# A change to a kernel

A Trainium2 kernel in raw Bass. Each change is traced through the code before it is run; then its result is given, and at the end why.

## The inputs

From the reference program:

~~~python
kernel_name = 'mk_cond_resid_d1_seqx_r4_b29770'
_drawn_inputs = setup_inputs
def setup_inputs(seed: int=0):
    np.random.seed(seed)
    _w = jnp.asarray
    def _rec_inputs():
        import jax
        import jax.numpy as jnp
        _rk = jax.random.key(seed)
        x = -0.000125 + 0.9999 * jax.random.normal(jax.random.fold_in(_rk, 1), (8, 256, 256), jnp.float32)
        _lenS = 256 - jax.random.randint(jax.random.fold_in(_rk, 7), (8,), 0, max(1, 256 // 4) + 1, jnp.int32)
        _lenS2 = 256 - jax.random.randint(jax.random.fold_in(_rk, 8), (8,), 0, max(1, 256 // 4) + 1, jnp.int32)
        cond_1024 = -0.00493535 + 1.00056 * jax.random.normal(jax.random.fold_in(_rk, 11), (8, 256), jnp.float32)
        return (x, cond_1024)
    x, cond_1024 = _rec_inputs()
    def _L0_cond_setup():
        import jax, jax.numpy as jnp
        import numpy as np
        def _lstm(x, h0, Wx, Wh, b):
            H = h0.shape[1]
            xW = jnp.einsum('ntd,dk->ntk', x, Wx) + b
            c0 = jnp.zeros_like(h0)
            def step(carry, xw_t):
                prev_h, prev_c = carry
                a = xw_t + prev_h @ Wh
                i = jax.nn.sigmoid(a[:, :H])
                f = jax.nn.sigmoid(a[:, H:2 * H])
                o = jax.nn.sigmoid(a[:, 2 * H:3 * H])
                g = jnp.tanh(a[:, 3 * H:])
                next_c = f * prev_c + i * g
                next_h = o * jnp.tanh(next_c)
                return ((next_h, next_c), next_h)
            _, hs = jax.lax.scan(step, (h0, c0), jnp.swapaxes(xW, 0, 1))
            return jnp.swapaxes(hs, 0, 1)
        key = jax.random.key(seed)
        k_x, k_h0, k_wx, k_wh = jax.random.split(key, 4)
        N, T, D, H = (64, 128, 256, 256)
        x = jax.random.normal(k_x, (N, T, D), dtype=jnp.float32)
        h0 = jax.random.normal(k_h0, (N, H), dtype=jnp.float32)
        Wx = jax.random.normal(k_wx, (D, 4 * H), dtype=jnp.float32) / jnp.sqrt(jnp.float32(D))
        Wh = jax.random.normal(k_wh, (H, 4 * H), dtype=jnp.float32) / jnp.sqrt(jnp.float32(H))
        b = jnp.zeros((4 * H,), dtype=jnp.float32)
        return {'x': x, 'h0': h0, 'Wx': Wx, 'Wh': Wh, 'b': b}
    _L0_cond_all = _L0_cond_setup()
    _L0_cond_in = {k: v for k, v in _L0_cond_all.items() if k in ('Wx', 'Wh', 'b')}
    del _L0_cond_all
    return {'x': x, 'cond_1024': cond_1024, 'L0_cond_Wx': _L0_cond_in['Wx'], 'L0_cond_Wh': _L0_cond_in['Wh'], 'L0_cond_b': _L0_cond_in['b']}
def setup_inputs(seed=0):
    import zlib
    import numpy as np
    out = dict(_drawn_inputs(seed))
    spreads = {'L0_cond_b': (0.0, 0.1)}
    factors = {'cond_1024': 4.727}
    for name, (base, spread) in spreads.items():
        noise = np.random.default_rng([zlib.crc32(name.encode()), seed]).standard_normal(out[name].shape)
        drawn = base * np.exp(spread * noise) if base else spread * noise
        out[name] = jnp.asarray(drawn.astype(out[name].dtype))
    for name, factor in factors.items():
        out[name] = (out[name] * factor).astype(out[name].dtype)
    return out
~~~

## The kernel

This version passes the check below.

~~~python
from contextlib import ExitStack
import concourse.bass as bass
from concourse import mybir
F32 = mybir.dt.float32
ALU = mybir.AluOpType
ACT = mybir.ActivationFunctionType
def lstm_residual_kernel(nc, x, cond, Wx, Wh, b, out):
    N, T, D = x.shape
    HID = cond.shape[1]
    P = 128
    U = 32
    NJ = P // U
    NC = HID // P
    NM = 4 * NC
    I, F, O, G = range(4)
    BLOCK = P // N
    NBLK = T // BLOCK
    IFG = 3 * N
    STEP = NM * N
    assert D == HID and NC == 2 and T % BLOCK == 0
    AT = {I: 0, F: N, G: 2 * N}
    PARTS = [slice(0, IFG), slice(IFG, 2 * IFG), slice(2 * IFG, STEP)]
    H0_AT, B_AT = NC * P, NC * P + NC * N
    GAIN = {I: 2.0, F: 2.0, O: 2.0, G: 4.0}
    x_blocks = x.rearrange("n (k t) d -> k t n d", t=BLOCK)
    out_blocks = out.rearrange("n (k t) d -> k t n d", t=BLOCK)
    with ExitStack() as ctx:
        def sb(name, shape, dt=F32):
            return ctx.enter_context(nc.sbuf_tensor(name, shape, dt))
        def pb(name):
            return ctx.enter_context(nc.psum_tensor(name, [P, 512], F32))
        def sem(name):
            return ctx.enter_context(nc.semaphore(name))
        wx = sb("wx", [P, NC, 4 * HID])
        wh = sb("wh", [P, NC, 4 * HID])
        b_in = sb("b_in", [NM, P])
        bias = sb("bias", [P, NM])
        ident = sb("ident", [P, P])
        x_all = sb("x_all", [P, NBLK, D])
        cond_in = sb("cond_in", [N, HID])
        xT = [sb(f"xT{i}", [P, NC, P]) for i in range(2)]
        xproj = [sb(f"xproj{i}", [P, BLOCK, STEP]) for i in range(2)]
        h0T = sb("h0T", [P, NC, N])
        hist = [sb(f"hist{i}", [P, NC, BLOCK, N]) for i in range(2)]
        gates = sb("gates", [P, 2, NC, 4 * N])
        tanh_o = sb("tanh_o", [P, NC, N])
        products = sb("products", [P, NC, 2 * N])
        tanh_c = sb("tanh_c", [P, NC, N])
        gates_ps = [[pb(f"gates_ps{k}{part}") for part in range(3)] for k in range(2)]
        proj_ps = pb("proj_ps")
        turn_ps = pb("turn_ps")
        def c_ps(t, c):
            return gates_ps[t % 2][c][:, IFG:IFG + N]
        wx_loaded = [sem(f"wx_loaded{c}") for c in range(NC)]
        wh_loaded = sem("wh_loaded")
        b_loaded = sem("b_loaded")
        cond_loaded = sem("cond_loaded")
        x_loaded = [sem(f"x_loaded{i}") for i in range(3)]
        y_stored = sem("y_stored")
        ident_set = sem("ident_set")
        c_zeroed = sem("c_zeroed")
        bias_set = sem("bias_set")
        wh_scaled = sem("wh_scaled")
        x_turned = sem("x_turned")
        xT_ready = sem("xT_ready")
        h0_ready = sem("h0_ready")
        proj_done = sem("proj_done")
        xproj_ready = sem("xproj_ready")
        ifg_done = [sem(f"ifg_done{c}") for c in range(NC)]
        o_done = sem("o_done")
        tanh_done = [sem(f"tanh_done{c}") for c in range(NC)]
        products_done = [sem(f"products_done{c}") for c in range(NC)]
        c_ready = [sem(f"c_ready{c}") for c in range(NC)]
        c_kept = sem("c_kept")
        tanh_c_done = [sem(f"tanh_c_done{c}") for c in range(NC)]
        h_ready = [sem(f"h_ready{c}") for c in range(NC)]
        h_turned = sem("h_turned")
        y_ready = sem("y_ready")
        def x_is_loaded(engine, k):
            if k < 2:
                engine.wait_ge(x_loaded[k], 16)
            else:
                engine.wait_ge(x_loaded[2], 16 * (NBLK - 2))
        def piece_at(k, s):
            i = s + 2
            return (k + 1, i // NC, i % NC) if i < BLOCK else (k + 2, (i - BLOCK) // NC, i % NC)
        block = ctx.enter_context(nc.Block())
        @block.sync
        def _(sp):
            sp.dma_start(x_all[:, 0, :], x_blocks[0]).then_inc(x_loaded[0], 16)
            sp.dma_start(cond_in[:, :], cond[:, :]).then_inc(cond_loaded, 16)
            sp.dma_start(b_in[:, :], b.rearrange("(m p) -> m p", p=P)).then_inc(b_loaded, 16)
            sp.dma_start(x_all[:, 1, :], x_blocks[1]).then_inc(x_loaded[1], 16)
            sp.dma_start(wh[:, 1, :], Wh[P:2 * P, :]).then_inc(wh_loaded, 16)
            for k in range(2, NBLK):
                sp.dma_start(x_all[:, k, :], x_blocks[k]).then_inc(x_loaded[2], 16)
            for k in range(NBLK):
                sp.wait_ge(y_ready, k + 1)
                sp.dma_start(out_blocks[k], x_all[:, k, :]).then_inc(y_stored, 16)
            sp.wait_ge(y_stored, 16 * NBLK)
        @block.gpsimd
        def _(pool):
            nc.gpsimd.memset(ident[:, :], 0.0).then_inc(ident_set, 1)
            pool.wait_ge(ident_set, 1)
            nc.gpsimd.affine_select(out=ident[:, :], in_=ident[:, :], compare_op=ALU.not_equal, fill=1.0,
                                    base=0, pattern=[[-1, P]], channel_multiplier=1).then_inc(ident_set, 1)
        @block.scalar
        def _(act):
            for c in range(NC):
                act.dma_start(wx[:, c, :], Wx[P * c:P * (c + 1), :]).then_inc(wx_loaded[c], 16)
            act.dma_start(wh[:, 0, :], Wh[0:P, :]).then_inc(wh_loaded, 16)
            for t in range(T):
                for c in range(NC):
                    act.wait_ge(ifg_done[c], t + 1)
                    nc.scalar.activation(gates[:, t % 2, c, 0:IFG], gates_ps[t % 2][c][:, 0:IFG], ACT.Tanh, scale=0.25
                                         ).then_inc(tanh_done[c], 1)
                act.wait_ge(o_done, t + 1)
                nc.scalar.activation(tanh_o[:, :, :].rearrange("p c n -> p (c n)"), gates_ps[t % 2][2][:, 0:NC * N],
                                     ACT.Tanh, scale=0.25)
                for c in range(NC):
                    act.wait_ge(c_ready[c], t + 1)
                    nc.scalar.activation(tanh_c[:, c, :], c_ps(t, c), ACT.Tanh, scale=0.5).then_inc(tanh_c_done[c], 1)
        @block.vector
        def _(dve):
            def copy_xT(k):
                dve.wait_ge(x_turned, k + 1)
                nc.vector.tensor_copy(xT[k % 2][:, :, :].rearrange("p c r -> p (c r)"), turn_ps[:, 0:NC * P]
                                      ).then_inc(xT_ready, 1)
            def copy_proj(kb, m, ps):
                q, c = divmod(m, NC)
                at = 2 * IFG + N * c if q == O else IFG * c + AT[q]
                dve.wait_ge(proj_done, NM * kb + m + 1)
                nc.vector.tensor_scalar(xproj[kb % 2][:, :, at:at + N], ps[:, 0:P].rearrange("p (t n) -> p t n", n=N),
                                        GAIN[q], bias[:, m:m + 1], ALU.mult, ALU.add).then_inc(xproj_ready, 1)
            def add_x(k):
                dve.wait_ge(h_turned, k + 1)
                nc.vector.scalar_tensor_tensor(out=x_all[:, k, :], in0=turn_ps[:, NC * P:2 * NC * P], scalar=0.5,
                                               in1=x_all[:, k, :], op0=ALU.mult, op1=ALU.add).then_inc(y_ready, 1)
            def add_up(c, to):
                return nc.vector.scalar_tensor_tensor(out=to, in0=products[:, c, N:2 * N], scalar=0.5,
                                                      in1=products[:, c, 0:N], op0=ALU.mult, op1=ALU.add)
            def step(k, s):
                t = BLOCK * k + s
                def multiply(c):
                    g = gates[:, t % 2, c, :]
                    dve.wait_ge(tanh_done[c], t + 1)
                    nc.vector.scalar_tensor_tensor(out=products[:, c, :], in0=g[:, 0:2 * N], scalar=1.0,
                                                   in1=g[:, 2 * N:4 * N], op0=ALU.add, op1=ALU.mult
                                                   ).then_inc(products_done[c], 1)
                def new_c(c):
                    dve.wait_ge(products_done[c], t + 1)
                    add_up(c, c_ps(t, c)).then_inc(c_ready[c], 1)
                def keep_c(c):
                    add_up(c, gates[:, (t + 1) % 2, c, 3 * N:4 * N]).then_inc(c_kept, 1)
                def hidden(c):
                    dve.wait_ge(tanh_c_done[c], t + 1)
                    nc.vector.scalar_tensor_tensor(out=hist[k % 2][:, c, s, :], in0=tanh_o[:, c, :], scalar=1.0,
                                                   in1=tanh_c[:, c, :], op0=ALU.add, op1=ALU.mult
                                                   ).then_inc(h_ready[c], 1)
                multiply(0)
                new_c(0)
                multiply(1)
                keep_c(0)
                new_c(1)
                hidden(0)
                keep_c(1)
                hidden(1)
            nc.vector.memset(gates[:, 0, :, 3 * N:4 * N], 0.0).then_inc(c_zeroed, 1)
            copy_xT(0)
            nc.vector.tensor_scalar(h0T[:, :, :].rearrange("p c n -> p (c n)"), turn_ps[:, H0_AT:H0_AT + NC * N],
                                    2.0, None, ALU.mult).then_inc(h0_ready, 1)
            nc.vector.tensor_scalar(bias[:, 0:NC * G], turn_ps[:, B_AT:B_AT + NC * G], GAIN[I], None, ALU.mult
                                    ).then_inc(bias_set, 1)
            nc.vector.tensor_scalar(bias[:, NC * G:NM], turn_ps[:, B_AT + NC * G:B_AT + NM], GAIN[G], None, ALU.mult
                                    ).then_inc(bias_set, 1)
            dve.wait_ge(bias_set, 2)
            first_ps = [proj_ps, *gates_ps[0], *gates_ps[1], turn_ps]
            for m in range(NM):
                copy_proj(0, m, first_ps[m])
            dve.wait_ge(wh_loaded, 16 * NC)
            nc.vector.tensor_scalar(wh[:, :, G * HID:4 * HID], wh[:, :, G * HID:4 * HID], 2.0, None, ALU.mult
                                    ).then_inc(wh_scaled, 1)
            copy_xT(1)
            copy_proj(1, 0, proj_ps)
            dve.wait_ge(c_zeroed, 1)
            for k in range(NBLK):
                for s in range(BLOCK):
                    step(k, s)
                    if s % 2 == 1:
                        kb, m, c = piece_at(k, s)
                        if kb < NBLK:
                            copy_proj(kb, m, proj_ps)
                    if s == 4 and k >= 1:
                        add_x(k - 1)
                    if s == 10 and k + 2 < NBLK:
                        copy_xT(k + 2)
            add_x(NBLK - 1)
        @block.tensor
        def _(pe):
            def turn_x(k):
                x_is_loaded(pe, k)
                for c in range(NC):
                    last = nc.tensor.transpose(turn_ps[:, P * c:P * (c + 1)], x_all[:, k, P * c:P * (c + 1)], ident[:, :])
                return last
            def turn_h(k):
                for c in range(NC):
                    last = nc.tensor.transpose(turn_ps[:, P * (NC + c):P * (NC + c + 1)],
                                               hist[k % 2][:, c, :, :].rearrange("p t n -> p (t n)"), ident[:, :])
                last.then_inc(h_turned, 1)
            def project(kb, m, c, ps):
                return nc.tensor.matmul(ps[:, 0:P], wx[:, c, P * m:P * (m + 1)], xT[kb % 2][:, c, :],
                                        start=(c == 0), stop=(c == NC - 1), skip_group_check=True)
            def inject(k, s):
                t = BLOCK * k + s
                for part, cols in enumerate(PARTS):
                    for j in range(NJ):
                        nc.tensor.matmul(gates_ps[t % 2][part][U * j:U * (j + 1), 0:cols.stop - cols.start],
                                         ident[:, U * j:U * (j + 1)], xproj[k % 2][:, s, cols],
                                         start=True, stop=False, skip_group_check=True)
            def h_before(t, c):
                if t == 0:
                    return h0T[:, c, :]
                return hist[(t - 1) // BLOCK % 2][:, c, (t - 1) % BLOCK, :]
            def recur(t, c, part, q, to, at):
                for j in range(NJ):
                    col = HID * q + P * to + U * j
                    last = nc.tensor.matmul(gates_ps[t % 2][part][U * j:U * (j + 1), at:at + N], wh[:, c, col:col + U],
                                            h_before(t, c), start=False, stop=(c == NC - 1), skip_group_check=True)
                return last
            def step(k, s):
                t = BLOCK * k + s
                pe.wait_ge(h_ready[0], t) if t else pe.wait_ge(h0_ready, 1)
                for q in (I, F, G):
                    recur(t, 0, 0, q, 0, AT[q])
                for q in (I, F):
                    recur(t, 0, 1, q, 1, AT[q])
                if t:
                    pe.wait_ge(h_ready[1], t)
                for q in (I, F, G):
                    last = recur(t, 1, 0, q, 0, AT[q])
                last.then_inc(ifg_done[0], 1)
                recur(t, 0, 1, G, 1, AT[G])
                for q in (I, F, G):
                    last = recur(t, 1, 1, q, 1, AT[q])
                last.then_inc(ifg_done[1], 1)
                for c in range(NC):
                    for to in range(NC):
                        last = recur(t, c, 2, O, to, N * to)
                last.then_inc(o_done, 1)
                if s < BLOCK - 1:
                    inject(k, s + 1)
                elif k < NBLK - 1:
                    pe.wait_ge(xproj_ready, NM * (k + 2))
                    inject(k + 1, 0)
                kb, m, c = piece_at(k, s)
                if kb < NBLK:
                    if c == 0:
                        pe.wait_ge(xT_ready, kb + 1)
                        pe.wait_ge(xproj_ready, NM * kb + m)
                    last = project(kb, m, c, proj_ps)
                    if c == NC - 1:
                        last.then_inc(proj_done, 1)
                if s == 4 and k >= 1:
                    turn_h(k - 1)
                if s == 10 and k + 2 < NBLK:
                    turn_x(k + 2).then_inc(x_turned, 1)
            def warm_up(count):
                for _ in range(count):
                    nc.tensor.matmul(gates_ps[1][2][:, 0:P], ident[:, :], ident[:, :], start=True, stop=True)
            pe.wait_ge(ident_set, 2)
            warm_up(12)
            turn_x(0)
            pe.wait_ge(cond_loaded, 16)
            for c in range(NC):
                nc.tensor.transpose(turn_ps[:, H0_AT + N * c:H0_AT + N * (c + 1)], cond_in[:, P * c:P * (c + 1)],
                                    ident[0:N, 0:N])
            pe.wait_ge(b_loaded, 16)
            nc.tensor.transpose(turn_ps[:, B_AT:B_AT + NM], b_in[:, :], ident[0:NM, 0:NM]).then_inc(x_turned, 1)
            warm_up(4)
            pe.wait_ge(xT_ready, 1)
            pe.wait_ge(bias_set, 2)
            first_ps = [proj_ps, *gates_ps[0], *gates_ps[1], turn_ps]
            for c in range(NC):
                pe.wait_ge(wx_loaded[c], 16)
                for m in range(NM):
                    last = project(0, m, c, first_ps[m])
                    if c == NC - 1:
                        last.then_inc(proj_done, 1)
            pe.wait_ge(xproj_ready, NM)
            turn_x(1).then_inc(x_turned, 1)
            inject(0, 0)
            pe.wait_ge(xT_ready, 2)
            for c in range(NC):
                last = project(1, 0, c, proj_ps)
            last.then_inc(proj_done, 1)
            pe.wait_ge(wh_scaled, 1)
            for k in range(NBLK):
                for s in range(BLOCK):
                    step(k, s)
            pe.wait_ge(h_ready[0], T)
            pe.wait_ge(h_ready[1], T)
            turn_h(NBLK - 1)
_INS = ['x', 'cond_1024', 'L0_cond_Wx', 'L0_cond_Wh', 'L0_cond_b']
_OUTS = [((8, 256, 256), 'float32')]
def kernel(**inputs):
    import numpy as _np
    import concourse.bacc as _bacc
    from concourse import mybir as _mybir
    from concourse.bass_utils import run_bass_kernel_spmd as _run
    nc = _bacc.Bacc("TRN2", target_bir_lowering=False, num_devices=1)
    arrays, args = {}, []
    for name in _INS:
        a = _np.ascontiguousarray(inputs[name])
        arrays[f"in_{name}_dram"] = a
        args.append(nc.dram_tensor(f"in_{name}_dram", a.shape, _mybir.dt.from_np(a.dtype), kind="ExternalInput").ap())
    for i, (shape, dtype) in enumerate(_OUTS):
        dt = _mybir.dt.from_np(_np.dtype(dtype))
        args.append(nc.dram_tensor(f"out_{i}_dram", shape, dt, kind="ExternalOutput").ap())
    lstm_residual_kernel(nc, *args)
    r = _run(nc, [arrays], core_ids=[0])
    got = tuple(r.results[0][f"out_{i}_dram"] for i in range(len(_OUTS)))
    return got[0]
~~~

## The check

Each version is built for the chip and then run in the instruction-level simulator with its race detector on. The run must end, and the outputs must be finite and agree with the reference within bounds. A version can fail by a data race, a semaphore race, a deadlock, NaN or inf, wrong values, a read of memory that it has not written, or a refusal by the build. The simulator fills memory that was never written with NaN and refuses most reads of bytes that still belong to an earlier tile. The race detector takes semaphore waits and drains, with what follows from them, as order. Queue order serves between TensorE's matmuls and transposes, except in the row-tile case below; on another engine it does not order a compute instruction's write after an earlier compute instruction's read, whatever the distance. It also counts as data races, when nothing orders them, two engines on one PSUM bank and 32-partition quadrant, reads included; two matmuls from different row tiles of one tiling mode into one bank and quadrant; and two Pool instructions in which different Q7 cores both read or both write the same 16 partitions, the cores being counted from each operand's start partition. A wait on an engine's compute instruction covers its earlier compute instructions. Most reads of SBUF or PSUM bytes last written under another tensor's name are refused, padding included.

## Change 1, to the kernel above

~~~diff
--- before.py
+++ after.py
@@ -13,17 +13,19 @@
     NC = HID // P
     NM = 4 * NC
     I, F, O, G = range(4)
-    BLOCK = P // N
-    NBLK = T // BLOCK
-    IFG = 3 * N
-    STEP = NM * N
-    assert D == HID and NC == 2 and T % BLOCK == 0
-    AT = {I: 0, F: N, G: 2 * N}
-    PARTS = [slice(0, IFG), slice(IFG, 2 * IFG), slice(2 * IFG, STEP)]
-    H0_AT, B_AT = NC * P, NC * P + NC * N
-    GAIN = {I: 2.0, F: 2.0, O: 2.0, G: 4.0}
-    x_blocks = x.rearrange("n (k t) d -> k t n d", t=BLOCK)
-    out_blocks = out.rearrange("n (k t) d -> k t n d", t=BLOCK)
+    BODY = 4
+    NW = T // BODY
+    W = BODY * N
+    TICK = 16 // BODY
+    RING = 4
+    STEP = 3 * 3 * N
+    assert D == HID and NC == 2 and T % (BODY * RING) == 0
+    PIECES = [(I, 0), (F, 0), (G, 0), (I, 1), (F, 1), (G, 1), (O, 0), (O, 1)]
+    THIRD = {I: 0, F: 1, G: 2}
+    x_steps = x.rearrange("n t d -> t n d")
+    out_steps = out.rearrange("n t d -> t n d")
+    def window_rows(steps, w, c):
+        return steps[BODY * w:BODY * (w + 1), :, P * c:P * (c + 1)]
     with ExitStack() as ctx:
         def sb(name, shape, dt=F32):
             return ctx.enter_context(nc.sbuf_tensor(name, shape, dt))
@@ -36,111 +38,157 @@
         b_in = sb("b_in", [NM, P])
         bias = sb("bias", [P, NM])
         ident = sb("ident", [P, P])
-        x_all = sb("x_all", [P, NBLK, D])
+        twice = sb("twice", [2 * W, 2 * W])
         cond_in = sb("cond_in", [N, HID])
-        xT = [sb(f"xT{i}", [P, NC, P]) for i in range(2)]
-        xproj = [sb(f"xproj{i}", [P, BLOCK, STEP]) for i in range(2)]
-        h0T = sb("h0T", [P, NC, N])
-        hist = [sb(f"hist{i}", [P, NC, BLOCK, N]) for i in range(2)]
+        x_first = sb("x_first", [2 * W, D])
+        x_rows = sb("x_rows", [W, D])
+        xT_first = sb("xT_first", [P, NC, 2 * W])
+        xT = sb("xT", [P, NC, W])
+        xproj = [sb(f"xproj{i}", [P, BODY, STEP]) for i in range(2)]
+        y = sb("y", [NC * W, RING, P])
+        h = sb("h", [P, NC, BODY, N])
+        hist = sb("hist", [P, NC, W])
         gates = sb("gates", [P, 2, NC, 4 * N])
         tanh_o = sb("tanh_o", [P, NC, N])
         products = sb("products", [P, NC, 2 * N])
         tanh_c = sb("tanh_c", [P, NC, N])
-        gates_ps = [[pb(f"gates_ps{k}{part}") for part in range(3)] for k in range(2)]
+        gates_ps = ctx.enter_context(nc.psum_tensor("gates_ps", [P, 2, 3, 512], F32))
         proj_ps = pb("proj_ps")
         turn_ps = pb("turn_ps")
-        def c_ps(t, c):
-            return gates_ps[t % 2][c][:, IFG:IFG + N]
+        def preact(t, part, count):
+            at = N * ((t - 1) % BODY)
+            return gates_ps[:, t % 2, part, 0:3 * W].rearrange("p (g w) -> p g w", w=W)[:, 0:count, at:at + N]
+        def turned_x():
+            return turn_ps[:, 0:NC * W]
+        def turned_h():
+            return turn_ps[0:NC * W, 2 * P:3 * P]
         wx_loaded = [sem(f"wx_loaded{c}") for c in range(NC)]
         wh_loaded = sem("wh_loaded")
         b_loaded = sem("b_loaded")
         cond_loaded = sem("cond_loaded")
-        x_loaded = [sem(f"x_loaded{i}") for i in range(3)]
-        y_stored = sem("y_stored")
+        x_first_loaded = sem("x_first_loaded")
+        x_rows_loaded = sem("x_rows_loaded")
+        y_loaded = [sem(f"y_loaded{r}") for r in range(RING)]
+        y_stored = [sem(f"y_stored{r}") for r in range(RING)]
         ident_set = sem("ident_set")
-        c_zeroed = sem("c_zeroed")
+        banks_written = sem("banks_written")
+        zeros_set = sem("zeros_set")
+        x_first_turned = sem("x_first_turned")
+        inputs_turned = sem("inputs_turned")
+        xT_first_ready = sem("xT_first_ready")
         bias_set = sem("bias_set")
+        wx_scaled = sem("wx_scaled")
         wh_scaled = sem("wh_scaled")
         x_turned = sem("x_turned")
         xT_ready = sem("xT_ready")
-        h0_ready = sem("h0_ready")
         proj_done = sem("proj_done")
         xproj_ready = sem("xproj_ready")
+        gates_seeded = sem("gates_seeded")
         ifg_done = [sem(f"ifg_done{c}") for c in range(NC)]
         o_done = sem("o_done")
         tanh_done = [sem(f"tanh_done{c}") for c in range(NC)]
         products_done = [sem(f"products_done{c}") for c in range(NC)]
         c_ready = [sem(f"c_ready{c}") for c in range(NC)]
-        c_kept = sem("c_kept")
         tanh_c_done = [sem(f"tanh_c_done{c}") for c in range(NC)]
         h_ready = [sem(f"h_ready{c}") for c in range(NC)]
+        hist_ready = sem("hist_ready")
         h_turned = sem("h_turned")
         y_ready = sem("y_ready")
-        def x_is_loaded(engine, k):
-            if k < 2:
-                engine.wait_ge(x_loaded[k], 16)
-            else:
-                engine.wait_ge(x_loaded[2], 16 * (NBLK - 2))
-        def piece_at(k, s):
-            i = s + 2
-            return (k + 1, i // NC, i % NC) if i < BLOCK else (k + 2, (i - BLOCK) // NC, i % NC)
         block = ctx.enter_context(nc.Block())
         @block.sync
         def _(sp):
-            sp.dma_start(x_all[:, 0, :], x_blocks[0]).then_inc(x_loaded[0], 16)
+            def load_rows(w):
+                w = min(w, NW - 1)
+                sp.dma_start(x_rows[:, :], x_steps[BODY * w:BODY * (w + 1)]).then_inc(x_rows_loaded, 16)
+            def load_y(w):
+                r, turn = w % RING, w // RING
+                if turn:
+                    sp.wait_ge(y_stored[r], 16 * NC * turn)
+                for c in range(NC):
+                    sp.dma_start(y[W * c:W * (c + 1), r, :], window_rows(x_steps, w, c)).then_inc(y_loaded[r], 16)
+            def store(w):
+                sp.wait_ge(y_ready, w + 1)
+                for c in range(NC):
+                    sp.dma_start(window_rows(out_steps, w, c), y[W * c:W * (c + 1), w % RING, :]
+                                 ).then_inc(y_stored[w % RING], 16)
+            sp.dma_start(x_first[:, :], x_steps[0:2 * BODY]).then_inc(x_first_loaded, 16)
+            sp.dma_start(b_in[:, :], b.rearrange("(m p) -> m p", p=P)).then_inc(b_loaded, 16)
             sp.dma_start(cond_in[:, :], cond[:, :]).then_inc(cond_loaded, 16)
-            sp.dma_start(b_in[:, :], b.rearrange("(m p) -> m p", p=P)).then_inc(b_loaded, 16)
-            sp.dma_start(x_all[:, 1, :], x_blocks[1]).then_inc(x_loaded[1], 16)
             sp.dma_start(wh[:, 1, :], Wh[P:2 * P, :]).then_inc(wh_loaded, 16)
-            for k in range(2, NBLK):
-                sp.dma_start(x_all[:, k, :], x_blocks[k]).then_inc(x_loaded[2], 16)
-            for k in range(NBLK):
-                sp.wait_ge(y_ready, k + 1)
-                sp.dma_start(out_blocks[k], x_all[:, k, :]).then_inc(y_stored, 16)
-            sp.wait_ge(y_stored, 16 * NBLK)
+            load_rows(2)
+            load_y(0)
+            for i in range(NW):
+                sp.wait_ge(x_turned, i + 1)
+                if i + 1 < NW:
+                    load_rows(i + 3)
+                if i > 1:
+                    store(i - 2)
+                if i + 1 < NW:
+                    load_y(i + 1)
+            store(NW - 2)
+            store(NW - 1)
+            for r in range(RING):
+                sp.wait_ge(y_stored[r], 16 * NC * (NW // RING))
         @block.gpsimd
         def _(pool):
             nc.gpsimd.memset(ident[:, :], 0.0).then_inc(ident_set, 1)
             pool.wait_ge(ident_set, 1)
             nc.gpsimd.affine_select(out=ident[:, :], in_=ident[:, :], compare_op=ALU.not_equal, fill=1.0,
                                     base=0, pattern=[[-1, P]], channel_multiplier=1).then_inc(ident_set, 1)
+            nc.gpsimd.memset(twice[:, :], 0.0).then_inc(ident_set, 1)
+            pool.wait_ge(ident_set, 3)
+            nc.gpsimd.affine_select(out=twice[:, :], in_=twice[:, :], compare_op=ALU.not_equal, fill=2.0,
+                                    base=0, pattern=[[-1, 2 * W]], channel_multiplier=1).then_inc(ident_set, 1)
         @block.scalar
         def _(act):
             for c in range(NC):
                 act.dma_start(wx[:, c, :], Wx[P * c:P * (c + 1), :]).then_inc(wx_loaded[c], 16)
             act.dma_start(wh[:, 0, :], Wh[0:P, :]).then_inc(wh_loaded, 16)
+            def seed(t):
+                if t % BODY == 0:
+                    act.wait_ge(xproj_ready, t // BODY + 1)
+                at = N * ((t - 1) % BODY)
+                nc.scalar.copy(gates_ps[:, t % 2, :, 0:3 * W].rearrange("p r (g w) -> p r g w", w=W)[:, :, :, at:at + N],
+                               xproj[t // BODY % 2][:, t % BODY, :].rearrange("p (r g n) -> p r g n", r=3, g=3)
+                               ).then_inc(gates_seeded, TICK)
+            def keep_h(w):
+                for c in range(NC):
+                    act.wait_ge(h_ready[c], TICK * (BODY * (w + 1) + 1))
+                act.wait_ge(h_turned, w + 1)
+                nc.scalar.copy(hist[:, :, :].rearrange("p c r -> p (c r)"),
+                               h[:, :, :, :].rearrange("p c t n -> p (c t n)")).then_inc(hist_ready, 16)
+            act.wait_ge(zeros_set, 4)
+            act.wait_ge(banks_written, 1)
+            seed(0)
             for t in range(T):
+                seed(t + 1)
+                if t and t % BODY == 0:
+                    keep_h(t // BODY - 1)
                 for c in range(NC):
                     act.wait_ge(ifg_done[c], t + 1)
-                    nc.scalar.activation(gates[:, t % 2, c, 0:IFG], gates_ps[t % 2][c][:, 0:IFG], ACT.Tanh, scale=0.25
-                                         ).then_inc(tanh_done[c], 1)
+                    nc.scalar.activation(gates[:, t % 2, c, 0:3 * N].rearrange("p (g n) -> p g n", n=N), preact(t, c, 3),
+                                         ACT.Tanh, scale=0.25).then_inc(tanh_done[c], 1)
                 act.wait_ge(o_done, t + 1)
-                nc.scalar.activation(tanh_o[:, :, :].rearrange("p c n -> p (c n)"), gates_ps[t % 2][2][:, 0:NC * N],
-                                     ACT.Tanh, scale=0.25)
+                nc.scalar.activation(tanh_o[:, :, :], preact(t, 2, NC), ACT.Tanh, scale=0.25)
                 for c in range(NC):
                     act.wait_ge(c_ready[c], t + 1)
-                    nc.scalar.activation(tanh_c[:, c, :], c_ps(t, c), ACT.Tanh, scale=0.5).then_inc(tanh_c_done[c], 1)
+                    nc.scalar.activation(tanh_c[:, c, :], gates[:, (t + 1) % 2, c, 3 * N:4 * N], ACT.Tanh, scale=0.5
+                                         ).then_inc(tanh_c_done[c], 1)
+            keep_h(NW - 1)
         @block.vector
         def _(dve):
-            def copy_xT(k):
-                dve.wait_ge(x_turned, k + 1)
-                nc.vector.tensor_copy(xT[k % 2][:, :, :].rearrange("p c r -> p (c r)"), turn_ps[:, 0:NC * P]
-                                      ).then_inc(xT_ready, 1)
-            def copy_proj(kb, m, ps):
-                q, c = divmod(m, NC)
-                at = 2 * IFG + N * c if q == O else IFG * c + AT[q]
-                dve.wait_ge(proj_done, NM * kb + m + 1)
-                nc.vector.tensor_scalar(xproj[kb % 2][:, :, at:at + N], ps[:, 0:P].rearrange("p (t n) -> p t n", n=N),
-                                        GAIN[q], bias[:, m:m + 1], ALU.mult, ALU.add).then_inc(xproj_ready, 1)
-            def add_x(k):
-                dve.wait_ge(h_turned, k + 1)
-                nc.vector.scalar_tensor_tensor(out=x_all[:, k, :], in0=turn_ps[:, NC * P:2 * NC * P], scalar=0.5,
-                                               in1=x_all[:, k, :], op0=ALU.mult, op1=ALU.add).then_inc(y_ready, 1)
-            def add_up(c, to):
-                return nc.vector.scalar_tensor_tensor(out=to, in0=products[:, c, N:2 * N], scalar=0.5,
-                                                      in1=products[:, c, 0:N], op0=ALU.mult, op1=ALU.add)
-            def step(k, s):
-                t = BLOCK * k + s
+            def copy_proj(w, ps, width, at):
+                nc.vector.tensor_tensor(xproj[w % 2][:, :, 0:NM * N].rearrange("p t (m n) -> p m t n", n=N),
+                                        ps[:, 0:NM * width].rearrange("p (m w) -> p m w", w=width)[:, :, at:at + W]
+                                        .rearrange("p m (t n) -> p m t n", n=N),
+                                        bias[:, :].unsqueeze(2).unsqueeze(3).to_broadcast([P, NM, BODY, N]), ALU.add
+                                        ).then_inc(xproj_ready, 1)
+            def add_x(w):
+                dve.wait_ge(h_turned, w + 2)
+                dve.wait_ge(y_loaded[w % RING], 16 * NC * (w // RING + 1))
+                nc.vector.scalar_tensor_tensor(out=y[:, w % RING, :], in0=turned_h(), scalar=0.5, in1=y[:, w % RING, :],
+                                               op0=ALU.mult, op1=ALU.add).then_inc(y_ready, 1)
+            def step(t):
                 def multiply(c):
                     g = gates[:, t % 2, c, :]
                     dve.wait_ge(tanh_done[c], t + 1)
@@ -149,157 +197,153 @@
                                                    ).then_inc(products_done[c], 1)
                 def new_c(c):
                     dve.wait_ge(products_done[c], t + 1)
-                    add_up(c, c_ps(t, c)).then_inc(c_ready[c], 1)
-                def keep_c(c):
-                    add_up(c, gates[:, (t + 1) % 2, c, 3 * N:4 * N]).then_inc(c_kept, 1)
+                    nc.vector.scalar_tensor_tensor(out=gates[:, (t + 1) % 2, c, 3 * N:4 * N], in0=products[:, c, N:2 * N],
+                                                   scalar=0.5, in1=products[:, c, 0:N], op0=ALU.mult, op1=ALU.add
+                                                   ).then_inc(c_ready[c], 1)
                 def hidden(c):
                     dve.wait_ge(tanh_c_done[c], t + 1)
-                    nc.vector.scalar_tensor_tensor(out=hist[k % 2][:, c, s, :], in0=tanh_o[:, c, :], scalar=1.0,
+                    nc.vector.scalar_tensor_tensor(out=h[:, c, t % BODY, :], in0=tanh_o[:, c, :], scalar=1.0,
                                                    in1=tanh_c[:, c, :], op0=ALU.add, op1=ALU.mult
-                                                   ).then_inc(h_ready[c], 1)
+                                                   ).then_inc(h_ready[c], TICK)
                 multiply(0)
                 new_c(0)
                 multiply(1)
-                keep_c(0)
                 new_c(1)
                 hidden(0)
-                keep_c(1)
                 hidden(1)
-            nc.vector.memset(gates[:, 0, :, 3 * N:4 * N], 0.0).then_inc(c_zeroed, 1)
-            copy_xT(0)
-            nc.vector.tensor_scalar(h0T[:, :, :].rearrange("p c n -> p (c n)"), turn_ps[:, H0_AT:H0_AT + NC * N],
-                                    2.0, None, ALU.mult).then_inc(h0_ready, 1)
-            nc.vector.tensor_scalar(bias[:, 0:NC * G], turn_ps[:, B_AT:B_AT + NC * G], GAIN[I], None, ALU.mult
-                                    ).then_inc(bias_set, 1)
-            nc.vector.tensor_scalar(bias[:, NC * G:NM], turn_ps[:, B_AT + NC * G:B_AT + NM], GAIN[G], None, ALU.mult
-                                    ).then_inc(bias_set, 1)
-            dve.wait_ge(bias_set, 2)
-            first_ps = [proj_ps, *gates_ps[0], *gates_ps[1], turn_ps]
-            for m in range(NM):
-                copy_proj(0, m, first_ps[m])
+            nc.vector.memset(gates[:, 0, :, 3 * N:4 * N], 0.0).then_inc(zeros_set, 1)
+            nc.vector.memset(h[:, :, 0:BODY - 1, :], 0.0).then_inc(zeros_set, 1)
+            nc.vector.memset(hist[:, :, :], 0.0).then_inc(hist_ready, 16)
+            for tile in xproj:
+                nc.vector.memset(tile[:, :, NM * N:STEP], 0.0).then_inc(zeros_set, 1)
+            dve.wait_ge(x_first_turned, 1)
+            nc.vector.tensor_copy(xT_first[:, :, :].rearrange("p c r -> p (c r)"), proj_ps[:, 0:NC * 2 * W]
+                                  ).then_inc(xT_first_ready, 1)
+            for c in range(NC):
+                dve.wait_ge(wx_loaded[c], 16)
+                nc.vector.tensor_scalar(wx[:, c, G * HID:4 * HID], wx[:, c, G * HID:4 * HID], 2.0, None, ALU.mult
+                                        ).then_inc(wx_scaled, 1)
+            dve.wait_ge(inputs_turned, 1)
+            for m, (q, c) in enumerate(PIECES):
+                at = NC * N + NC * q + c
+                nc.vector.tensor_scalar(bias[:, m:m + 1], turn_ps[:, at:at + 1], 4.0 if q == G else 2.0, None, ALU.mult
+                                        ).then_inc(bias_set, 1)
+            for c in range(NC):
+                nc.vector.tensor_scalar(h[:, c, BODY - 1, :], turn_ps[:, N * c:N * (c + 1)], 2.0, None, ALU.mult
+                                        ).then_inc(h_ready[c], TICK)
             dve.wait_ge(wh_loaded, 16 * NC)
             nc.vector.tensor_scalar(wh[:, :, G * HID:4 * HID], wh[:, :, G * HID:4 * HID], 2.0, None, ALU.mult
                                     ).then_inc(wh_scaled, 1)
-            copy_xT(1)
-            copy_proj(1, 0, proj_ps)
-            dve.wait_ge(c_zeroed, 1)
-            for k in range(NBLK):
-                for s in range(BLOCK):
-                    step(k, s)
-                    if s % 2 == 1:
-                        kb, m, c = piece_at(k, s)
-                        if kb < NBLK:
-                            copy_proj(kb, m, proj_ps)
-                    if s == 4 and k >= 1:
-                        add_x(k - 1)
-                    if s == 10 and k + 2 < NBLK:
-                        copy_xT(k + 2)
-            add_x(NBLK - 1)
+            dve.wait_ge(bias_set, NM)
+            dve.wait_ge(proj_done, 1)
+            for w in range(2):
+                copy_proj(w, proj_ps, 2 * W, W * w)
+            dve.wait_ge(zeros_set, 4)
+            for i in range(NW):
+                for s in range(BODY):
+                    step(BODY * i + s)
+                    if s == 0:
+                        dve.wait_ge(x_turned, i + 1)
+                        nc.vector.tensor_copy(xT[:, :, :].rearrange("p c r -> p (c r)"), turned_x()).then_inc(xT_ready, 16)
+                    if s == 2 and i:
+                        add_x(i - 1)
+                    if s == 3:
+                        dve.wait_ge(proj_done, i + 2)
+                        copy_proj(i + 2, proj_ps, W, 0)
+            add_x(NW - 1)
         @block.tensor
         def _(pe):
-            def turn_x(k):
-                x_is_loaded(pe, k)
-                for c in range(NC):
-                    last = nc.tensor.transpose(turn_ps[:, P * c:P * (c + 1)], x_all[:, k, P * c:P * (c + 1)], ident[:, :])
+            def turn_h():
+                for c in range(NC):
+                    last = nc.tensor.matmul(turned_h()[W * c:W * (c + 1), :], hist[:, c, :], ident[:, :],
+                                            start=True, stop=True, skip_group_check=True)
+                last.then_inc(h_turned, 1)
+            def turn_x():
+                for c in range(NC):
+                    for j in range(NJ):
+                        last = nc.tensor.matmul(turned_x()[U * j:U * (j + 1), W * c:W * (c + 1)],
+                                                x_rows[:, P * c + U * j:P * c + U * (j + 1)], twice[0:W, 0:W],
+                                                start=True, stop=True, skip_group_check=True)
+                last.then_inc(x_turned, 1)
+            def recur(s, c, part, q, to, third, j0=0, j1=NJ):
+                for j in range(j0, j1):
+                    col = HID * q + P * to + U * j
+                    last = nc.tensor.matmul(gates_ps[U * j:U * (j + 1), s % 2, part, W * third:W * (third + 1)],
+                                            wh[:, c, col:col + U], h[:, c, :, :].rearrange("p t n -> p (t n)"),
+                                            start=False, stop=(c == NC - 1), skip_group_check=True)
                 return last
-            def turn_h(k):
-                for c in range(NC):
-                    last = nc.tensor.transpose(turn_ps[:, P * (NC + c):P * (NC + c + 1)],
-                                               hist[k % 2][:, c, :, :].rearrange("p t n -> p (t n)"), ident[:, :])
-                last.then_inc(h_turned, 1)
-            def project(kb, m, c, ps):
-                return nc.tensor.matmul(ps[:, 0:P], wx[:, c, P * m:P * (m + 1)], xT[kb % 2][:, c, :],
-                                        start=(c == 0), stop=(c == NC - 1), skip_group_check=True)
-            def inject(k, s):
-                t = BLOCK * k + s
-                for part, cols in enumerate(PARTS):
+            def project(m, moving, width):
+                q, to = PIECES[m]
+                for c in range(NC):
                     for j in range(NJ):
-                        nc.tensor.matmul(gates_ps[t % 2][part][U * j:U * (j + 1), 0:cols.stop - cols.start],
-                                         ident[:, U * j:U * (j + 1)], xproj[k % 2][:, s, cols],
-                                         start=True, stop=False, skip_group_check=True)
-            def h_before(t, c):
-                if t == 0:
-                    return h0T[:, c, :]
-                return hist[(t - 1) // BLOCK % 2][:, c, (t - 1) % BLOCK, :]
-            def recur(t, c, part, q, to, at):
-                for j in range(NJ):
-                    col = HID * q + P * to + U * j
-                    last = nc.tensor.matmul(gates_ps[t % 2][part][U * j:U * (j + 1), at:at + N], wh[:, c, col:col + U],
-                                            h_before(t, c), start=False, stop=(c == NC - 1), skip_group_check=True)
+                        col = HID * q + P * to + U * j
+                        last = nc.tensor.matmul(proj_ps[U * j:U * (j + 1), width * m:width * (m + 1)], wx[:, c, col:col + U],
+                                                moving[:, c, :], start=(c == 0), stop=(c == NC - 1), skip_group_check=True)
                 return last
-            def step(k, s):
-                t = BLOCK * k + s
-                pe.wait_ge(h_ready[0], t) if t else pe.wait_ge(h0_ready, 1)
+            def step(tick, s):
+                now = tick + TICK * (s + 1)
+                pe.wait_ge(h_ready[0], now)
                 for q in (I, F, G):
-                    recur(t, 0, 0, q, 0, AT[q])
-                for q in (I, F):
-                    recur(t, 0, 1, q, 1, AT[q])
-                if t:
-                    pe.wait_ge(h_ready[1], t)
+                    recur(s, 0, 0, q, 0, THIRD[q])
+                recur(s, 0, 1, I, 1, THIRD[I])
+                recur(s, 0, 1, F, 1, THIRD[F], 0, NJ // 2)
+                pe.wait_ge(h_ready[1], now)
                 for q in (I, F, G):
-                    last = recur(t, 1, 0, q, 0, AT[q])
+                    last = recur(s, 1, 0, q, 0, THIRD[q])
                 last.then_inc(ifg_done[0], 1)
-                recur(t, 0, 1, G, 1, AT[G])
+                recur(s, 0, 1, F, 1, THIRD[F], NJ // 2, NJ)
+                recur(s, 0, 1, G, 1, THIRD[G])
                 for q in (I, F, G):
-                    last = recur(t, 1, 1, q, 1, AT[q])
+                    last = recur(s, 1, 1, q, 1, THIRD[q])
                 last.then_inc(ifg_done[1], 1)
                 for c in range(NC):
                     for to in range(NC):
-                        last = recur(t, c, 2, O, to, N * to)
+                        last = recur(s, c, 2, O, to, to)
                 last.then_inc(o_done, 1)
-                if s < BLOCK - 1:
-                    inject(k, s + 1)
-                elif k < NBLK - 1:
-                    pe.wait_ge(xproj_ready, NM * (k + 2))
-                    inject(k + 1, 0)
-                kb, m, c = piece_at(k, s)
-                if kb < NBLK:
-                    if c == 0:
-                        pe.wait_ge(xT_ready, kb + 1)
-                        pe.wait_ge(xproj_ready, NM * kb + m)
-                    last = project(kb, m, c, proj_ps)
-                    if c == NC - 1:
-                        last.then_inc(proj_done, 1)
-                if s == 4 and k >= 1:
-                    turn_h(k - 1)
-                if s == 10 and k + 2 < NBLK:
-                    turn_x(k + 2).then_inc(x_turned, 1)
-            def warm_up(count):
-                for _ in range(count):
-                    nc.tensor.matmul(gates_ps[1][2][:, 0:P], ident[:, :], ident[:, :], start=True, stop=True)
+            def warm_up(bank):
+                return nc.tensor.matmul(bank[:, 0:P], ident[:, :], ident[:, :], start=True, stop=True)
             pe.wait_ge(ident_set, 2)
-            warm_up(12)
-            turn_x(0)
+            for i in range(10):
+                warm_up(gates_ps[:, 0, i % 3, :])
+            pe.wait_ge(ident_set, 4)
+            pe.wait_ge(x_first_loaded, 16)
+            for c in range(NC):
+                last = nc.tensor.matmul(proj_ps[:, 2 * W * c:2 * W * (c + 1)], x_first[:, P * c:P * (c + 1)], twice[:, :],
+                                        start=True, stop=True, skip_group_check=True)
+            last.then_inc(x_first_turned, 1)
             pe.wait_ge(cond_loaded, 16)
             for c in range(NC):
-                nc.tensor.transpose(turn_ps[:, H0_AT + N * c:H0_AT + N * (c + 1)], cond_in[:, P * c:P * (c + 1)],
-                                    ident[0:N, 0:N])
+                nc.tensor.transpose(turn_ps[:, N * c:N * (c + 1)], cond_in[:, P * c:P * (c + 1)], ident[0:N, 0:N])
             pe.wait_ge(b_loaded, 16)
-            nc.tensor.transpose(turn_ps[:, B_AT:B_AT + NM], b_in[:, :], ident[0:NM, 0:NM]).then_inc(x_turned, 1)
-            warm_up(4)
-            pe.wait_ge(xT_ready, 1)
-            pe.wait_ge(bias_set, 2)
-            first_ps = [proj_ps, *gates_ps[0], *gates_ps[1], turn_ps]
-            for c in range(NC):
-                pe.wait_ge(wx_loaded[c], 16)
-                for m in range(NM):
-                    last = project(0, m, c, first_ps[m])
-                    if c == NC - 1:
-                        last.then_inc(proj_done, 1)
-            pe.wait_ge(xproj_ready, NM)
-            turn_x(1).then_inc(x_turned, 1)
-            inject(0, 0)
-            pe.wait_ge(xT_ready, 2)
-            for c in range(NC):
-                last = project(1, 0, c, proj_ps)
+            nc.tensor.transpose(turn_ps[:, N * NC:N * NC + NM], b_in[:, :], ident[0:NM, 0:NM]
+                                ).then_inc(inputs_turned, 1)
+            for i in range(6):
+                last = warm_up(gates_ps[:, i // 3, i % 3, :])
+            last.then_inc(banks_written, 1)
+            pe.wait_ge(xT_first_ready, 1)
+            pe.wait_ge(wx_scaled, NC)
+            for m in range(NM):
+                last = project(m, xT_first, 2 * W)
             last.then_inc(proj_done, 1)
             pe.wait_ge(wh_scaled, 1)
-            for k in range(NBLK):
-                for s in range(BLOCK):
-                    step(k, s)
-            pe.wait_ge(h_ready[0], T)
-            pe.wait_ge(h_ready[1], T)
-            turn_h(NBLK - 1)
+            pe.wait_ge(gates_seeded, TICK)
+            with pe.Fori(0, 16 * NW, 16) as tick:
+                for s in range(BODY):
+                    step(tick, s)
+                    pe.wait_ge(gates_seeded, tick + TICK * (s + 2))
+                    if s == 0:
+                        pe.wait_ge(hist_ready, tick + 16)
+                        pe.wait_ge(x_rows_loaded, tick + 16)
+                        turn_h()
+                        turn_x()
+                    if s == 1:
+                        pe.wait_ge(xT_ready, tick + 16)
+                    for m in ((), (0, 1, 2), (3, 4, 5), (6, 7))[s]:
+                        last = project(m, xT, W)
+                    if s == BODY - 1:
+                        last.then_inc(proj_done, 1)
+            pe.wait_ge(hist_ready, 16 * (NW + 1))
+            turn_h()
 _INS = ['x', 'cond_1024', 'L0_cond_Wx', 'L0_cond_Wh', 'L0_cond_b']
 _OUTS = [((8, 256, 256), 'float32')]
 def kernel(**inputs):
~~~

### Trace

1. The hunks in order.
- Constants: BODY=4, NW=64, W=32, TICK=4, RING=4, STEP=72; `PIECES` reorders gates.
- Buffers: `x_all` goes; `twice` [64,64], `x_first`, `x_rows` [32,256], `xT`, `y` [64,4,128], `h`, `hist` come. `gates_ps` becomes one [P,2,3,512] tensor (6 banks), plus `proj_ps` and `turn_ps`: 8 banks.
- Semaphores: `gates_seeded`, `hist_ready`, `banks_written`, `zeros_set` and others.
- sync: rows reloaded per window, a ring of `y`, stores two windows late.
- gpsimd: `twice` built.
- scalar: `seed(t)` writes PSUM, `keep_h` copies `h` to `hist`.
- vector: c lives only in `gates`; `copy_proj` is one tensor_tensor per window.
- tensor: a `Fori` of 64 trips with four steps each; recurrent matmuls use all four slots of `h` as moving operand, `start=False`.

2. Seeded accumulation. `recur` has `start=False` on banks that ScalarE wrote. The Trainium skill's PSUM page says such a matmul adds where the bit is set, and that ScalarE writes leave bits alone. `warm_up` covers columns 0:128 of all six banks with `start=True`; columns 0:96 are used. No later `start=True` touches `gates_ps`. Bits stay set, so each matmul adds. A third holds 32 columns (4 slots × 8); only slot (t-1)%4 is seeded and read. The other slots accumulate old sums.

3. Do the unused slots grow to inf or pollute? Slot at is overwritten by `seed(t)`. For t in bank t%2, slot (t-1)%4: bank 0 sees t=0 slot 3, t=2 slot 1, t=4 slot 3. Each is reseeded every four steps; slots 0 and 2 of bank 0 accumulate over 128 steps of bounded values, finite and never read. The initial data there are identity values, finite.

4. Does slot (t-1)%4 of `h` hold h(t-1) at step t? `hidden` writes `h[:, c, t % BODY]`; initial h goes to slot 3, and t=0 reads slot 3. It does. Other slots are zeroed by memset: `zeros_set`. Does TensorE wait for that memset? Its first read of `h` follows `h_ready[0]` from a later VectorE instruction, and a wait covers earlier compute instructions. Closed.

5. Semaphores of `h_ready`: initial +4, then +4 per step. At step t=4i+s, now = 16i+4(s+1) = 4(t+1): initial plus t steps. Right. `hidden` at t writes slot t%4 while TensorE may still read all slots at step t: is that ordered? hidden(0) waits `tanh_c_done[0]`, which ScalarE issues after `o_done` t+1 in its queue. A wait on ScalarE's compute instruction covers its earlier compute instructions, among them the tanh_o that waited for o_done, the last recur of step t. So all step t reads of `h` are done. Between `h_ready[0]` and `h_ready[1]`, step t+1 reads c=0 slots only while hidden(1) writes c=1. Closed.

6. `seed(t+1)` writes bank set (t+1)%2 while step t runs in t%2. ScalarE issues it after step t-1's tanh_o, which read those banks and was behind `o_done` t. Same engine: does queue order serve ScalarE's write after its own earlier read? seed(t+1) writes slot t%4; tanh at t-1 read slot (t-2)%4: different bytes. The last read of slot t%4 there was at t-3, with seeds between. The checker does not take queue order for a write after an earlier read, so a wait must serve: before this seed ScalarE waited `c_ready[c]` for t-1, and VectorE before that waited `tanh_done[c]`, t-1, covering the older tanh. tanh_o of t-3 lies before tanh_done of t-2. Closed.
TensorE's step t+1 waits `gates_seeded` tick+4(s+2): after step t, seeds through t+1, count 4(t+2). Right. At the last trip: seed(256) exists, as the loop calls `seed(t + 1)` for t=255; it needs `xproj_ready` 65. VectorE produces 2+64=66. Window 64 is in `xproj[0]`. Count closes.

7. `seed` reads `xproj[w%2]`; `copy_proj(i+2)` overwrites `xproj[i%2]` after step 4i+3. Seed of window i's last step, 4i+3, runs before tanh of 4i+2; VectorE waits on tanh_done of 4i+3, covering it. Next, TensorE waits: the projection for window i+2 is in steps 1..3 of trip i, reading `xT`, then `proj_done` i+2 (initial 1). TensorE rewrites `proj_ps` in trip i+1 at step 1, after `h_ready` of step 4i+4, later than copy_proj on VectorE. It covers. Initially both copies precede the loop: trip 0's projection at s=1 is behind `h_ready` 8, after them.

8. Shapes: `copy_proj` output p m t n (8,4,8), at xproj 0:64; input width slice rearranged. Dims are 4 per side counting p. STEP columns: r*24+g*8 with m=3r+g; PIECES matches: part 0 I,F,G; part 1; part 2 O0,O1,zero. Seed's AP is p,r,g,n with r step 512. It writes three banks in one instruction; the skill's errata page allows multi-bank reads, while for writes the Trainium skill does not say, though it measured a PSUM AP crossing into the next bank for both engines. GAIN for x: `twice` gives 2x, wx G scaled 2: 4 for G, 2 others; h stored as 2h and wh G doubled. Consistent with scale=0.25.

9. `turn_ps` bank: ScalarE never touches it. VectorE reads turned_x (cols 0:64) and turned_h (256:384, partitions 0:64); TensorE writes both in s=0. VectorE's copy at s=0 waits `x_turned` i+1, issued after turn_h: no TensorE write follows until trip i+1's s=0, which is behind `h_ready[0]` and `h_ready[1]` of t=4i+4. add_x(i-1) runs at s=2 of trip i, before step 4i+3. Closed. But trip i's turn: hidden inputs read by VectorE before turn_x(0)? h init on VectorE precedes `h_ready`. Closed. Add_x(w) waits h_turned w+2: trip 0 turns zeros, trip 1 turns window 0, read at i=1, s=2. Final: turn 65, add_x(63) waits 65. Its bank is free: add_x(62) precedes `hidden`, hence `keep_h(63)`.

10. Row tiles. turn_h uses K=128; turn_x uses K=32 with M=32, a row tile at partitions 0, into column tiles. `turn_h` writes quadrants 0 and 1 of `turn_ps` with K=128, 32 columns. Different tiling modes, as K=32 M=32 is 32×32 against 128×32. The check names only row tiles of one tiling mode, and every turn_x matmul sits in row tile 0. Initial transposes use K=8 and M=128; then later matmuls are far behind waits. `x_first` K=64 alone in `proj_ps`. Closed.

11. `hist`: `keep_h(w)` after seed(t+1) at t=4(w+1), waits `h_ready` 4(4w+5), i.e. steps through 4w+3, and `h_turned` w+1. h_turned w+1 comes from trip w, long past. TensorE's trip w+1, s=0 waits hist_ready 16(w+2): memset + w+1 copies. Right. hist write by ScalarE then `hidden` at t=4w+4 writing slot 0: behind tanh_done of that step, after keep_h. Other order, keep_h w=0 over VectorE's memset: h_ready covers it. Does `hist_ready` mix increments from VectorE and ScalarE? Ordered by h_ready. Fori trip 0 waits hist_ready 16: TensorE needs only the memset. Closed. The wait 32 in trip 1 does not deadlock: step 4 needs seeds and `h_ready`, and ScalarE's keep_h precedes its tanh.

12. DMA. `x_rows_loaded`: load_rows(2) then i+3 after `x_turned` i+1; one in flight, since x_turned i+1 needed 16(i+1). Loads 1+63=64; last w clamped to 63. `y_loaded[r]`: two DMAs to 32 in one slot, next reload after `y_stored[r]` 32·turn. load_y(i+1) for i=3, slot 0: store(0) issued at i=2, store(1) at i=3. Good. store(i-2) at i waits y_ready i-1; add_x(i-2) occurs in trip i-1. No cycle. Two `y_stored` increments per store, waits at full counts only. Final: 32·16=512 each. Load partitions: destination y[32c.., r, :] from [4,8,128] DRAM; element orders match.
add_x has SBUF in1 and PSUM in0, both from partition 0. Rows: partition 32c+8s+n; turned_h row W*c+r with column hidden%128. Matches.

13. Pool: two memsets and two affine_selects; `twice` memset follows ident's select without a wait but on other bytes; wait 3 covers. Dual read of partitions 0:64 by the same cores from the same start: core assignment is identical. Closed.

14. c write: `new_c` at t writes gates[(t+1)%2] 3N:4N; multiply(t-1) on VectorE read it, behind products_done waits. tanh_c of t-1 read the other parity; tanh_c at t-2 of this slot's bytes precedes tanh_done t. ScalarE's `gates` write 0:3N at t against multiply t-2: c_ready of t-1 covers. tanh_o rewritten at t after hidden t-1: ordered through o_done ← h_ready[1]. tanh_c at t after hidden t-1: c_ready t covers. `products` rewrite at t: new_c(t-1) is covered through c_ready → tanh_c → h_ready → tanh_done.

15. `xT` rewritten at s=0 of trip i+1 against projections of trip i: x_turned covers. Projection m=() at s=0 does nothing, and `last` is not used. PE waits at xT_ready tick+16 with no base: i+1 copies. Right. First seed against warm-ups: `banks_written`, with `zeros_set` 4 summing VectorE increments only, so no ambiguity. The register waits in `Fori` use monotone semaphores up to 16·64+20=1044.

16. `proj_ps` initial: 8×64=512 columns, exactly one bank, `start` clearing bits per quadrant: m outer, c inner, so each group closes before the next start. The x_first output there is read by VectorE before xT_first_ready. Closed.

17. Nothing found fails. The riskiest access is ScalarE's `seed` under `start=False`, closed by `warm_up` over all six banks and the `gates_seeded` wait. What remains open is the builder's view of the four-dimensional and multi-bank operands and the `Fori` register wait. The forecast is a pass.

Verdict before the run: it passes the check (chance of passing: 77 in 100).

### Result

The version passed the check. It also gave the right result on a Trainium2 chip.

## Why change 1 passed

A near version failed with a data race:

~~~text
PsumBankConflict: PSUM bank conflict (core 0): DVE READ(turn_ps) and the earlier PE WRITE(turn_ps) both use PSUM bank 7, partitions 0-31, and nothing orders them: the earlier instruction is PE instruction #15 and engine DVE is only synchronized with PE instructions through #12.
Prior Instruction I-7170 :  PE Matmult wait:S[b_loaded]>=16 out=[dt.float32@turn_ps_set+144:[[512, 128], [1, 8]]] in=[dt.float32@ident_set:[[128, 8], [1, 8]], dt.float32@b_in_set:[[128, 8], [1, 128]]] start_tensor_calc=True stop_tensor_calc=True is_transpose=True tile_size=(32, 128) tile_position=(0, 0)  update:S[inputs_turned]++1
[cut]
~~~

From that version to this one (the hunks that bear on the fault; 7 others are left out):

~~~diff
--- before.py
+++ after.py
@@ -69,9 +69,10 @@
         x_first_loaded = sem("x_first_loaded")
         x_rows_loaded = sem("x_rows_loaded")
-        y_loaded = sem("y_loaded")
-        y_stored = sem("y_stored")
+        y_loaded = [sem(f"y_loaded{r}") for r in range(RING)]
+        y_stored = [sem(f"y_stored{r}") for r in range(RING)]
         ident_set = sem("ident_set")
         banks_written = sem("banks_written")
         zeros_set = sem("zeros_set")
+        x_first_turned = sem("x_first_turned")
         inputs_turned = sem("inputs_turned")
         xT_first_ready = sem("xT_first_ready")
@@ -210,6 +217,6 @@
             for tile in xproj:
                 nc.vector.memset(tile[:, :, NM * N:STEP], 0.0).then_inc(zeros_set, 1)
-            dve.wait_ge(inputs_turned, 1)
-            nc.vector.tensor_copy(xT_first[:, :, :].rearrange("p c r -> p (c r)"), turn_ps[:, 0:NC * 2 * W]
+            dve.wait_ge(x_first_turned, 1)
+            nc.vector.tensor_copy(xT_first[:, :, :].rearrange("p c r -> p (c r)"), proj_ps[:, 0:NC * 2 * W]
                                   ).then_inc(xT_first_ready, 1)
             for c in range(NC):
@@ -217,12 +224,11 @@
                 nc.vector.tensor_scalar(wx[:, c, G * HID:4 * HID], wx[:, c, G * HID:4 * HID], 2.0, None, ALU.mult
                                         ).then_inc(wx_scaled, 1)
-            dve.wait_ge(inputs_turned, 2)
+            dve.wait_ge(inputs_turned, 1)
             for m, (q, c) in enumerate(PIECES):
-                at = 2 * NC * W + NC * N + NC * q + c
+                at = NC * N + NC * q + c
                 nc.vector.tensor_scalar(bias[:, m:m + 1], turn_ps[:, at:at + 1], 4.0 if q == G else 2.0, None, ALU.mult
                                         ).then_inc(bias_set, 1)
-            at = 2 * NC * W
-            for c in range(NC):
-                nc.vector.tensor_scalar(h[:, c, BODY - 1, :], turn_ps[:, at + N * c:at + N * (c + 1)], 2.0, None, ALU.mult
+            for c in range(NC):
+                nc.vector.tensor_scalar(h[:, c, BODY - 1, :], turn_ps[:, N * c:N * (c + 1)], 2.0, None, ALU.mult
                                         ).then_inc(h_ready[c], TICK)
             dve.wait_ge(wh_loaded, 16 * NC)
@@ -293,24 +304,21 @@
                 return nc.tensor.matmul(bank[:, 0:P], ident[:, :], ident[:, :], start=True, stop=True)
             pe.wait_ge(ident_set, 2)
+            for i in range(10):
+                warm_up(gates_ps[:, 0, i % 3, :])
+            pe.wait_ge(ident_set, 4)
+            pe.wait_ge(x_first_loaded, 16)
+            for c in range(NC):
+                last = nc.tensor.matmul(proj_ps[:, 2 * W * c:2 * W * (c + 1)], x_first[:, P * c:P * (c + 1)], twice[:, :],
+                                        start=True, stop=True, skip_group_check=True)
+            last.then_inc(x_first_turned, 1)
+            pe.wait_ge(cond_loaded, 16)
+            for c in range(NC):
+                nc.tensor.transpose(turn_ps[:, N * c:N * (c + 1)], cond_in[:, P * c:P * (c + 1)], ident[0:N, 0:N])
+            pe.wait_ge(b_loaded, 16)
+            nc.tensor.transpose(turn_ps[:, N * NC:N * NC + NM], b_in[:, :], ident[0:NM, 0:NM]
+                                ).then_inc(inputs_turned, 1)
             for i in range(6):
                 last = warm_up(gates_ps[:, i // 3, i % 3, :])
             last.then_inc(banks_written, 1)
-            for _ in range(4):
-                warm_up(proj_ps)
-            pe.wait_ge(ident_set, 4)
-            pe.wait_ge(x_first_loaded, 16)
-            for c in range(NC):
-                last = nc.tensor.matmul(turn_ps[:, 2 * W * c:2 * W * (c + 1)], x_first[:, P * c:P * (c + 1)], twice[:, :],
-                                        start=True, stop=True, skip_group_check=True)
-            last.then_inc(inputs_turned, 1)
-            pe.wait_ge(cond_loaded, 16)
-            at = 2 * NC * W
-            for c in range(NC):
-                nc.tensor.transpose(turn_ps[:, at + N * c:at + N * (c + 1)], cond_in[:, P * c:P * (c + 1)], ident[0:N, 0:N])
-            pe.wait_ge(b_loaded, 16)
-            nc.tensor.transpose(turn_ps[:, at + N * NC:at + N * NC + NM], b_in[:, :], ident[0:NM, 0:NM]
-                                ).then_inc(inputs_turned, 1)
-            for _ in range(4):
-                warm_up(proj_ps)
             pe.wait_ge(xT_first_ready, 1)
             pe.wait_ge(wx_scaled, NC)
@@ -325,13 +333,8 @@
                     pe.wait_ge(gates_seeded, tick + TICK * (s + 2))
                     if s == 0:
+                        pe.wait_ge(hist_ready, tick + 16)
                         pe.wait_ge(x_rows_loaded, tick + 16)
-                        for c in range(NC):
-                            for j in range(NJ):
-                                last = nc.tensor.matmul(turned_x()[U * j:U * (j + 1), W * c:W * (c + 1)],
-                                                        x_rows[:, P * c + U * j:P * c + U * (j + 1)], twice[0:W, 0:W],
-                                                        start=True, stop=True, skip_group_check=True)
-                        last.then_inc(x_turned, 1)
-                        pe.wait_ge(hist_ready, tick + 16)
                         turn_h()
+                        turn_x()
                     if s == 1:
                         pe.wait_ge(xT_ready, tick + 16)
~~~

The easiest place to break is `turn_ps`: it is one PSUM bank, and two engines must not be in it at once on the same quadrant. That rule comes from the stated check and the Trainium skill's PSUM page.

In the near version the x transposes, the cond transposes and the bias transpose all wrote `turn_ps`. VectorE's copy into `xT_first` read it after `dve.wait_ge(inputs_turned, 1)`. The message names `DVE READ(turn_ps)` and PE instruction #15, which waits on `b_loaded` and is the bias transpose. VectorE was synchronized only through #12. Counting 6 + 4 warm-ups and 2 x matmuls makes #12 the last x matmul, so the reader is likely that copy.

Here x goes to `proj_ps` and signals `x_first_turned`, and the copy reads `proj_ps[:, 0:NC * 2 * W]`. VectorE first reads `turn_ps` after `dve.wait_ge(inputs_turned, 1)`, now incremented once, by the bias transpose. TensorE's next `turn_ps` write sits in trip 0, behind `h_ready`, which VectorE increments after its bias and h reads.

The near version's loop had the same shape: `x_turned` rose before `turn_h()` wrote the same bank. That is likely a second conflict there (its run stopped earlier). Now `turn_h()` precedes `turn_x()`, so `x_turned` covers both.

The trace in hindsight. No step traces the start-up order that the near version broke: step 16 closes the x copy in `proj_ps` without naming the cond and bias transposes in `turn_ps`. Step 9 does close the loop form ("issued after turn_h") and the h reads.

False words: step 8, "for writes the Trainium skill does not say": the SBUF page records measured VectorE and ScalarE PSUM writes reaching the next bank. Step 15, "16·64+20=1044": the largest wait in the loop is 1008+20=1028.

The build and the run settle step 17's doubts about multi-bank operands and the `Fori` register waits.

To carry over. When several transposes share a PSUM bank and quadrant and another engine reads one early, check that every TensorE write to that bank and quadrant is either covered by a semaphore that the reader has waited on or itself waits for the reader, or that the early result lies in a different bank or quadrant.
